# A change to a kernel

A Trainium2 kernel in Tile for eight cores. Each change is traced through the code before it is run; then its result is given, and at the end why.

## The inputs

From the reference program:

~~~python
kernel_name = 'mk_decoder_postln_d1_seqx_r8_268561'
~~~

The reference program's inputs, by name, type and shape, before any split over the cores:

~~~text
x: bfloat16 [16, 128, 256]
ctx_2048: bfloat16 [16, 128, 256]
L0_attn_Wq: bfloat16 [256, 256]
L0_attn_bq: bfloat16 [256]
L0_attn_Wk: bfloat16 [64, 256]
L0_attn_bk: bfloat16 [64]
L0_attn_Wv: bfloat16 [64, 256]
L0_attn_bv: bfloat16 [64]
L0_attn_Wo: bfloat16 [256, 256]
L0_attn_bo: bfloat16 [256]
L0_attn_q_gain: bfloat16 [16]
L0_xattn_time_decay: bfloat16 [256]
L0_xattn_time_first: bfloat16 [256]
L0_ffn_up_weight: bfloat16 [1024, 256]
L0_ffn_down_weight: bfloat16 [256, 1024]
L0_ffn_up_scale: bfloat16 [1024]
L0_ffn_down_scale: bfloat16 [256]
L0_ffn_output_scale: bfloat16 [1]
~~~

## The kernel

This version passes the check below.

~~~python
import numpy as np
import ml_dtypes
from concourse import mybir
from concourse.replica_groups import get_cc_xor_peer_info
BF = mybir.dt.bfloat16
F32 = mybir.dt.float32
ALU = mybir.AluOpType
ACTF = mybir.ActivationFunctionType
AX = mybir.AxisListType
BIG = -1.0e30
NEG = -1.0e38
def input_shard_spec():
    s = ("core_a", "core_b", "hbm")
    return {"x": (s, None, None), "ctx_2048": (s, None, None)}
def _consts():
    bf = ml_dtypes.bfloat16
    p = np.arange(128)
    inv = 1.0 / 10000.0 ** (np.arange(0, 16, 2, dtype=np.float32) / 16)
    fr = np.outer(p.astype(np.float32), inv).astype(np.float32)
    cos, sin = np.cos(fr), np.sin(fr)
    rope = np.zeros((128, 2, 20, 16), np.float32)
    rope[:, 0, :, :8] = cos[:, None]
    rope[:, 0, :, 8:] = cos[:, None]
    rope[:, 1, :, :8] = sin[:, None]
    rope[:, 1, :, 8:] = -sin[:, None]
    rope[:, :, 16:20] *= 4.0
    r = np.arange(64)
    im = np.zeros((128, 256), np.float32)
    im[:, 0:128] = np.eye(128)
    im[:, 128:192] = (p[:, None] % 64) == r[None]
    im[:, 192:256] = np.where((p[:, None] % 64) > r[None], BIG, 0.0)
    sel = np.zeros((8, 12, 128), np.float32)
    for pp in range(2):
        for gp in range(2):
            sel[pp * 4 + 2 * gp, pp * 2 + gp, 0:64] = 1.0
            sel[pp * 4 + 2 * gp + 1, pp * 2 + gp, 64:128] = 1.0
        for g in range(4):
            sel[pp * 4 + g, 4 + pp * 4 + g, :] = 1.0
    return {
        "im": im.astype(bf),
        "rope": rope.reshape(128, 640).astype(bf),
        "sel": sel.reshape(8, 1536).astype(bf),
    }
def kernel(tc, ins, outs):
    nc = tc.nc
    out = outs[0]
    cst = {k: nc.inline_tensor(v, name="c_" + k) for k, v in _consts().items()}
    V, S, G, T = nc.vector, nc.scalar, nc.gpsimd, nc.tensor
    ld, la, lg = nc.sync.dma_start, nc.scalar.dma_start, nc.gpsimd.dma_start
    inp = {k: v[:] for k, v in ins.items()}
    with tc.sbuf_pool(name="cp", bufs=1) as cp, tc.sbuf_pool(name="wk", bufs=2) as wk, \
            tc.psum_pool(name="ps", bufs=2) as ps, tc.manual_schedule():
        im = cp.tile([128, 256], BF, name="im")
        ident = im[:, 0:128]
        xt = cp.tile([128, 2, 256], BF, name="xt")
        ct = cp.tile([128, 2, 256], BF, name="ct")
        wq = cp.tile([128, 2, 256], BF, name="wq")
        wkv = cp.tile([128, 256], BF, name="wkv")
        wo = cp.tile([128, 2, 256], BF, name="wo")
        up = cp.tile([128, 8, 256], BF, name="up")
        dn = cp.tile([128, 2, 1024], BF, name="dn")
        rope = cp.tile([128, 2, 20, 16], BF, name="rope")
        sel = cp.tile([128, 12, 128], BF, name="sel")
        brow = cp.tile([128, 640], BF, name="brow")
        rows = cp.tile([4, 128], BF, name="rows")
        gain = cp.tile([128, 16], BF, name="gain")
        usb = cp.tile([128, 1024], BF, name="usb")
        dsb = cp.tile([128, 256], BF, name="dsb")
        osb = cp.tile([128, 1], BF, name="osb")
        chk = cp.tile([1, 272], BF, name="chk")
        big = cp.tile([1, 1], F32, name="big")
        tk = [cp.tile([128, 1088], BF, name=f"tk{b}") for b in range(2)]
        warm = cp.tile([128, 512], BF, name="warm")
        V.memset(warm[:], 0.0)
        V.memset(brow[:], 0.0)
        def spin(n, cols=512):
            pw = ps.tile([128, 512], F32, tag="sc", name="pw")
            for i in range(n):
                T.matmul(pw[:, 0:cols], lhsT=warm[:, 0:128], rhs=warm[:, 0:cols], start=True, stop=True)
        spin(6)
        ld(out=xt[:], in_=inp["x"].rearrange("b p d -> p b d"))
        la(out=wq[:], in_=inp["L0_attn_Wq"].rearrange("(t p) d -> p t d", p=128))
        lg(out=wkv[64:128, :], in_=inp["L0_attn_Wv"])
        ld(out=im[:], in_=cst["im"][:])
        la(out=wkv[0:64, :], in_=inp["L0_attn_Wk"])
        lg(out=brow[0:1, 256:320], in_=inp["L0_attn_bk"].unsqueeze(0))
        lg(out=brow[0:1, 320:384], in_=inp["L0_attn_bv"].unsqueeze(0))
        ld(out=brow[0:1, 0:256], in_=inp["L0_attn_bq"].unsqueeze(0))
        S.preload_act_table_set("natural_log_exp_and_others")
        ld(out=rope[:].rearrange("p a h d -> p (a h d)"), in_=cst["rope"][:])
        ld(out=gain[:], in_=inp["L0_attn_q_gain"].partition_broadcast(128))
        ld(out=chk[:, 0:16], in_=inp["L0_attn_q_gain"].unsqueeze(0))
        ld(out=chk[:, 16:272], in_=inp["L0_xattn_time_first"].unsqueeze(0))
        ld(out=wo[:], in_=inp["L0_attn_Wo"].rearrange("(t p) d -> p t d", p=128))
        ld(out=up[:], in_=inp["L0_ffn_up_weight"].rearrange("(t p) d -> p t d", p=128))
        ld(out=usb[:], in_=inp["L0_ffn_up_scale"].partition_broadcast(128))
        ld(out=dn[:], in_=inp["L0_ffn_down_weight"].rearrange("(t p) d -> p t d", p=128))
        ld(out=ct[:], in_=inp["ctx_2048"].rearrange("b p d -> p b d"))
        ld(out=dsb[:], in_=inp["L0_ffn_down_scale"].partition_broadcast(128))
        ones = cp.tile([128, 128], BF, name="ones")
        V.memset(ones[:], 1.0)
        eps = cp.tile([128, 2], F32, name="eps")
        V.memset(eps[:, 0:1], 16 * 1.1920929e-07)
        V.memset(eps[:, 1:2], 1e-5)
        nm = [cp.tile([128, 2, 128], BF, name=f"nm{b}") for b in range(2)]
        ka = [cp.tile([128, 4, 64], BF, name=f"ka{b}") for b in range(2)]
        kb = [cp.tile([128, 4, 128], BF, name=f"kb{b}") for b in range(2)]
        va = [cp.tile([128, 2, 2, 17], BF, name=f"va{b}") for b in range(2)]
        vb = [cp.tile([128, 4, 17], BF, name=f"vb{b}") for b in range(2)]
        V.memset(sel[:], 0.0)
        lg(out=sel[0:8].rearrange("p a k -> p (a k)"), in_=cst["sel"][:])
        for b in range(2):
            V.memset(nm[b][:], 0.0)
            V.memset(tk[b][:, 512:1088], 0.0)
            V.memset(kb[b][64:128, :, 0:64], 0.0)
            V.memset(va[b][:], 0.0)
            V.memset(va[b][0:64, :, 0, 16:17], 1.0)
            V.memset(va[b][64:128, :, 1, 16:17], 1.0)
            V.memset(vb[b][:, :, 16:17], 1.0)
        xT = [cp.tile([128, 2, 192], BF, name=f"xT{b}") for b in range(2)]
        wT = cp.tile([128, 2, 384], BF, name="wT")
        for b in range(2):
            pt = ps.tile([128, 2, 128], BF, tag="tp", name="pt")
            for t in range(2):
                T.transpose(pt[:, t, :], xt[:, b, t * 128:(t + 1) * 128], ident)
            V.tensor_copy(out=xT[b][:, :, 64:192], in_=pt[:])
            V.tensor_copy(out=xT[b][:, :, 0:64], in_=pt[:, :, 0:64])
        for t in range(2):
            pt = ps.tile([128, 384], BF, tag=("sc", "st")[t], name="pt")
            for e in range(2):
                T.transpose(pt[:, e * 128:(e + 1) * 128], wq[:, e, t * 128:(t + 1) * 128], ident)
            T.transpose(pt[:, 256:384], wkv[:, t * 128:(t + 1) * 128], ident)
            S.copy(out=wT[:, t, :], in_=pt[:])
        for b in range(2):
            for c in range(2):
                V.tensor_copy(out=tk[b][:, c * 512:c * 512 + 512].rearrange("p (j x) -> p j x", x=128)[:, :, 64:128],
                              in_=im[:, 128 + c * 64:192 + c * 64].unsqueeze(1).to_broadcast([128, 4, 64]))
        qkb = [cp.tile([128, 20, 16], BF, name=f"qkb{b}") for b in range(2)]
        pqs = []
        for b in range(2):
            pq = ps.tile([128, 448], F32, tag="acc", name="pq")
            T.matmul(pq[:, 0:384], lhsT=xT[b][:, 0, 64:192], rhs=wT[:, 0, :], start=True, stop=False)
            T.matmul(pq[:, 0:384], lhsT=xT[b][:, 1, 64:192], rhs=wT[:, 1, :], start=False, stop=False)
            T.matmul(pq[:, 0:384], lhsT=ones[:], rhs=brow[:, 0:384], start=False, stop=False)
            for t in range(2):
                T.matmul(pq[:, 384:448], lhsT=xT[b][:, t, 0:128], rhs=wT[:, t, 320:384], start=False, stop=False)
            T.matmul(pq[:, 384:448], lhsT=ones[:], rhs=brow[:, 320:384], start=False, stop=True)
            pqs.append(pq)
        def head_norm(b):
            pq = pqs[b]
            sq = wk.tile([128, 320], F32, name="sq")
            ss = wk.tile([128, 20], F32, name="ss")
            rr = wk.tile([128, 20], F32, name="rr")
            t1 = wk.tile([128, 20, 16], BF, name="t1")
            t2 = wk.tile([128, 20, 16], BF, name="t2")
            V.tensor_copy(out=qkb[b][:].rearrange("p h d -> p (h d)"), in_=pq[:, 0:320])
            S.activation(out=sq[:], in_=qkb[b][:].rearrange("p h d -> p (h d)"), func=ACTF.Square)
            G.tensor_mul(out=t2[:, :, 0:8], in0=qkb[b][:, :, 8:16], in1=rope[:, 1, :, 0:8])
            G.tensor_mul(out=t2[:, :, 8:16], in0=qkb[b][:, :, 0:8], in1=rope[:, 1, :, 8:16])
            yield
            V.tensor_mul(out=t1[:], in0=qkb[b][:], in1=rope[:, 0])
            yield
            V.tensor_reduce(out=ss[:], in_=sq[:].rearrange("p (h d) -> p h d", d=16), axis=AX.X, op=ALU.add)
            S.activation(out=rr[:], in_=ss[:], func=ACTF.Ln, bias=eps[:, 0:1])
            S.activation(out=rr[:], in_=rr[:], func=ACTF.Exp, scale=-0.5)
            yield
            V.tensor_add(out=t1[:], in0=t1[:], in1=t2[:])
            V.tensor_mul(
                out=tk[b][:, 512:1088].rearrange("p (g x) -> p g x", x=144)[:, :, 0:16],
                in0=t1[:, 16:20, :],
                in1=rr[:, 16:20].unsqueeze(2).to_broadcast([128, 4, 16]))
            V.tensor_mul(out=rr[:, 0:16], in0=rr[:, 0:16], in1=gain[:])
            V.tensor_mul(
                out=tk[b][:, 0:512].rearrange("p (j x) -> p j x", j=4)[:, :, 0:64]
                    .rearrange("p j (g d) -> p g j d", g=4),
                in0=t1[:, 0:16, :].rearrange("p (g j) d -> p g j d", g=4),
                in1=rr[:, 0:16].rearrange("p (g j) -> p g j", g=4).unsqueeze(3).to_broadcast([128, 4, 4, 16]))
            yield
        def v_copy(b):
            pq = pqs[b]
            S.copy(out=vb[b][:, :, 0:16], in_=pq[:, 320:384].rearrange("p (g d) -> p g d", d=16))
            for i in range(2):
                S.copy(out=va[b][i * 64:(i + 1) * 64, :, i, 0:16],
                       in_=pq[i * 64:(i + 1) * 64, 384:448].rearrange("p (a i d) -> p a i d", i=2, d=16)[:, :, i, :])
        qT = [cp.tile([128, 2, 4, 64], BF, name=f"qT{b}") for b in range(2)]
        def k_transpose(b):
            pk = ps.tile([128, 4, 128], BF, tag="tp", name="pk")
            for g in range(4):
                T.transpose(pk[:, g, :], tk[b][:, 512 + g * 128:640 + g * 128], ident)
            cpy = S.copy if b else V.tensor_copy
            cpy(out=ka[b][:], in_=pk[:, :, 0:64])
            cpy(out=kb[b][:, :, 64:128], in_=pk[:, :, 64:128])
            V.tensor_copy(out=kb[b][0:64, :, 0:64], in_=ka[b][0:64, :, :])
        def q_transpose(b):
            pj = ps.tile([128, 4, 128], BF, tag="tp", name="pj")
            for j in range(4):
                T.transpose(pj[:, j, :], tk[b][:, j * 128:(j + 1) * 128], ident)
            S.copy(out=qT[b][:].rearrange("p c j q -> p j c q"), in_=pj[:].rearrange("p j (c q) -> p j c q", c=2))
        def layernorm(src, dst, act):
            st = wk.tile([128, 6], F32, tag="st6", name="st")
            mv = wk.tile([128, 2], F32, tag="mv", name="mv")
            rs = wk.tile([128, 3], F32, tag="rs", name="rs")
            V.bn_stats(out=st[:], in_=src)
            V.bn_aggr(out=mv[:], in_=st[:])
            S.activation(out=rs[:, 0:1], in_=mv[:, 1:2], func=ACTF.Ln, bias=eps[:, 1:2])
            S.activation(out=rs[:, 0:1], in_=rs[:, 0:1], func=ACTF.Exp, scale=-0.5)
            yield
            if act:
                V.tensor_scalar_mul(out=rs[:, 1:2], in0=mv[:, 0:1], scalar1=-1.0)
                S.activation(out=rs[:, 2:3], in_=rs[:, 1:2], func=ACTF.Identity, scale=rs[:, 0:1])
                S.activation(out=dst, in_=src, func=ACTF.Identity, scale=rs[:, 0:1], bias=rs[:, 2:3])
            else:
                V.tensor_scalar(out=dst, in0=src, scalar1=mv[:, 0:1], scalar2=rs[:, 0:1],
                                op0=ALU.subtract, op1=ALU.mult)
        x1 = [cp.tile([128, 256], BF, name=f"x1{b}") for b in range(2)]
        woT = cp.tile([128, 2, 256], BF, name="woT")
        def attention(b):
            pa_ = ps.tile([128, 2, 4, 64], F32, tag="sc", name="pa_")
            for p in range(2):
                T.matmul(pa_[:, p], lhsT=qT[b][:, 0, 2 * p:2 * p + 2, :], rhs=ka[b][:], start=True, stop=True)
            V.tensor_reduce(out=nm[b][:, 0, 0:8].rearrange("p (a g) -> p a g", a=2), in_=pa_[:], axis=AX.X,
                            op=ALU.max, negate=True)
            yield
            pb0 = ps.tile([128, 4, 128], F32, tag="sc", name="pb0")
            T.matmul(pb0[:], lhsT=qT[b][:, 1, 0:2, :], rhs=kb[b][:], start=True, stop=True)
            V.tensor_reduce(out=nm[b][:, 1, 0:4], in_=pb0[:], axis=AX.X, op=ALU.max, negate=True)
            yield
            for part in ("sc", "st"):
                if part == "st":
                    pst = ps.tile([128, 2, 4, 64], F32, tag="st", name="pst")
                    for gp in range(2):
                        T.matmul(pst[:, gp], lhsT=ka[b][:, 2 * gp:2 * gp + 2, :], rhs=qT[b][:, 0],
                                 start=(gp == 0), stop=False)
                else:
                    pb1 = ps.tile([128, 4, 128], F32, tag="sc", name="pb1")
                    T.matmul(pb1[:], lhsT=qT[b][:, 1, 2:4, :], rhs=kb[b][:], start=True, stop=True)
                    V.tensor_reduce(out=nm[b][:, 1, 4:8], in_=pb1[:], axis=AX.X, op=ALU.max, negate=True)
                yield
            pm = ps.tile([128, 128], BF, tag="tp", name="pm")
            mt0 = wk.tile([128, 128], BF, tag="mt0", name="mt0")
            T.transpose(pm[:], nm[b][:, 0, :], ident)
            S.copy(out=mt0[:], in_=pm[:])
            psb = [ps.tile([128, 2, 4, 64], F32, tag="st", name="psb0")]
            for i in range(2):
                T.matmul(psb[0][:, i], lhsT=kb[b][:, i, :], rhs=qT[b][:, 1], start=(i == 0), stop=False)
            for gp in range(2):
                for p in range(2):
                    T.matmul(pst[:, gp, 2 * p:2 * p + 2, :], lhsT=sel[:, p * 2 + gp, :], rhs=mt0[:],
                             start=False, stop=(gp == 1 and p == 1))
            pe = wk.tile([128, 2, 4, 64], BF, tag="pea", name="pe")
            S.activation(out=pe[:], in_=pst[:], func=ACTF.Exp)
            yield
            pm = ps.tile([128, 128], BF, tag="tp", name="pm")
            mt1 = wk.tile([128, 128], BF, tag="mt1", name="mt1")
            T.transpose(pm[:], nm[b][:, 1, :], ident)
            S.copy(out=mt1[:], in_=pm[:])
            yield
            pes = []
            for gp in range(2):
                if gp:
                    psb.append(ps.tile([128, 2, 4, 64], F32, tag="st", name="psb1"))
                    for i in range(2):
                        T.matmul(psb[gp][:, i], lhsT=kb[b][:, 2 * gp + i, :], rhs=qT[b][:, 1], start=(i == 0), stop=False)
                for i in range(2):
                    for p in range(2):
                        T.matmul(psb[gp][:, i, 2 * p:2 * p + 2, :], lhsT=sel[:, 4 + p * 4 + 2 * gp + i, :], rhs=mt1[:],
                                 start=False, stop=(i == 1 and p == 1))
                pb = wk.tile([128, 2, 4, 64], BF, tag=f"peb{gp}", name="pb")
                S.activation(out=pb[:], in_=psb[gp][:], func=ACTF.Exp)
                pes.append(pb)
                yield
            po = ps.tile([128, 2, 2, 4, 17], F32, tag="acc", name="po")
            for gp in range(2):
                for p in range(2):
                    T.matmul(po[:, 0, p, 2 * gp:2 * gp + 2, :], lhsT=pe[:, gp, 2 * p:2 * p + 2, :],
                             rhs=va[b][:, gp], start=True, stop=True)
            for gp in range(2):
                for i in range(2):
                    for p in range(2):
                        T.matmul(po[:, 1, p, 2 * gp + i, :], lhsT=pes[gp][:, i, 2 * p:2 * p + 2, :],
                                 rhs=vb[b][:, 2 * gp + i, :], start=True, stop=True)
            pov = po[:].rearrange("q c p g d -> q (c p g) d")
            rec = wk.tile([128, 16], F32, name="rec")
            V.reciprocal(out=rec[:], in_=pov[:, :, 16])
            on = wk.tile([128, 2, 128], BF, name="on")
            V.tensor_mul(out=on[:].rearrange("q c (h d) -> q (c h) d", d=16), in0=pov[:, :, 0:16],
                         in1=rec[:].unsqueeze(2).to_broadcast([128, 16, 16]))
            yield
            pa = ps.tile([128, 256], F32, tag="acc", name="pa")
            T.matmul(pa[:], lhsT=ident, rhs=xt[:, b, :], start=True, stop=False)
            T.matmul(pa[:], lhsT=ones[:], rhs=brow[:, 384:640], start=False, stop=False)
            pt = ps.tile([128, 2, 128], BF, tag="tp", name="pt")
            for c in range(2):
                T.transpose(pt[:, :, c * 64:(c + 1) * 64], on[:, c, :], ident)
            oT = wk.tile([128, 2, 128], BF, name="oT")
            S.copy(out=oT[:], in_=pt[:])
            T.matmul(pa[:], lhsT=oT[:, 0, :], rhs=woT[:, 0, :], start=False, stop=False)
            T.matmul(pa[:], lhsT=oT[:, 1, :], rhs=woT[:, 1, :], start=False, stop=True)
            yield
            yield from layernorm(pa[:], x1[b][:], False)
            yield
        upT = cp.tile([128, 2, 8, 128], BF, name="upT")
        dnT = cp.tile([128, 8, 256], BF, name="dnT")
        dsc = cp.tile([128, 256], BF, name="dsc")
        def prep_up():
            for t in range(2):
                for hh in range(2):
                    pt = ps.tile([128, 4, 128], BF, tag="st", name="pt")
                    for i in range(4):
                        T.transpose(pt[:, i, :], up[:, hh * 4 + i, t * 128:(t + 1) * 128], ident)
                    sl = upT[:, t, hh * 4:hh * 4 + 4, :]
                    S.activation(out=sl, in_=pt[:], func=ACTF.Sign)
                    G.tensor_mul(out=sl, in0=sl, in1=usb[:, hh * 512:hh * 512 + 512].rearrange("p (a b) -> p a b", a=4))
                    yield
        def prep_dn():
            G.tensor_mul(out=dsc[:], in0=dsb[:], in1=osb[:].to_broadcast([128, 256]))
            for hh in range(4):
                pt = ps.tile([128, 2, 256], BF, tag="st", name="pt")
                for i in range(2):
                    for t in range(2):
                        h = hh * 2 + i
                        T.transpose(pt[:, i, t * 128:(t + 1) * 128], dn[:, t, h * 128:(h + 1) * 128], ident)
                sl = dnT[:, hh * 2:hh * 2 + 2, :]
                S.activation(out=sl, in_=pt[:], func=ACTF.Sign)
                G.tensor_mul(out=sl, in0=sl, in1=dsc[:].unsqueeze(1).to_broadcast([128, 2, 256]))
                yield
        ctT = [cp.tile([128, 2, 128], BF, name=f"ctT{b}") for b in range(2)]
        cols = cp.tile([128, 4], F32, name="cols")
        edec = cp.tile([128, 2], F32, name="edec")
        ccp = cp.tile([128, 2], F32, name="ccp")
        ccn = cp.tile([128, 2], F32, name="ccn")
        wneg = cp.tile([128, 2, 128], F32, name="wneg")
        G.memset(wneg[:], 0.0)
        def prep_ct():
            for b in range(2):
                pt = ps.tile([128, 2, 128], BF, tag="tp", name="pt")
                for t in range(2):
                    T.transpose(pt[:, t, :], ct[:, b, t * 128:(t + 1) * 128], ident)
                V.tensor_copy(out=ctT[b][:], in_=pt[:])
        def prep_decay():
            G.memset(every[1][:, 1:, :], 0.0)
            pt = ps.tile([128, 4], BF, tag="tp", name="pt")
            T.transpose(pt[:], rows[:], ident[0:4, 0:4])
            S.copy(out=cols[:], in_=pt[:])
            S.activation(out=edec[:], in_=cols[:, 0:2], func=ACTF.Exp)
            G.tensor_sub(out=ccp[:], in0=edec[:], in1=cols[:, 2:4])
            G.tensor_sub(out=ccn[:], in0=cols[:, 2:4], in1=edec[:])
            for t in range(2):
                G.tensor_scalar(out=wneg[:, t, :], in0=wneg[:, t, :], scalar1=edec[:, t:t + 1], scalar2=-1.0,
                                op0=ALU.add, op1=ALU.mult)
                G.memset(wneg[:, t, 127:128], NEG)
        wop = cp.tile([128, 2, 2, 128], BF, name="wop")
        def permute_wo():
            for e in range(2):
                for a in range(2):
                    G.tensor_copy(out=wop[:, e, :, a * 64:a * 64 + 64].rearrange("p x (g d) -> p x g d", g=4),
                                  in_=wo[:, e, :].rearrange("p (g a x d) -> p a x g d", g=4, a=2, x=2)[:, a])
        def prep_wo():
            for jj in range(2):
                pt = ps.tile([128, 256], BF, tag="st", name="pt")
                for e in range(2):
                    T.transpose(pt[:, e * 128:(e + 1) * 128], wop[:, e, jj, :], ident)
                S.copy(out=woT[:, jj, :], in_=pt[:])
        x2 = [cp.tile([128, 256], BF, name=f"x2{b}") for b in range(2)]
        z = [cp.tile([128, 257], F32, name=f"z{b}") for b in range(2)]
        ab = [cp.tile([128, 2, 258], BF, name=f"ab{b}") for b in range(2)]
        for b in range(2):
            G.memset(z[b][:, 0:1], NEG)
            G.memset(ab[b][:, :, 0:2], 0.0)
        def wkv_layer(b):
            vT = ctT[b][:].rearrange("p t s -> p (t s)")
            pt = ps.tile([128, 256], BF, tag="tp", name="pt")
            for t in range(2):
                T.transpose(pt[:, t * 128:(t + 1) * 128], x1[b][:, t * 128:(t + 1) * 128], ident)
            V.tensor_tensor_scan(out=z[b][:, 1:257], data0=pt[:], data1=wneg[:].rearrange("p t s -> p (t s)"),
                                 initial=NEG, op0=ALU.max, op1=ALU.add)
            d1 = wk.tile([128, 256], F32, name="d1")
            V.tensor_sub(out=d1[:], in0=z[b][:, 0:256], in1=pt[:])
            yield
            m1 = wk.tile([128, 2, 256], F32, name="m1")
            m2 = wk.tile([128, 2, 256], F32, name="m2")
            V.tensor_scalar_min(out=m1[:, 0, :], in0=d1[:], scalar1=0.0)
            V.tensor_scalar(out=m1[:, 1, :], in0=d1[:], scalar1=0.0, scalar2=-1.0, op0=ALU.max, op1=ALU.mult)
            ex = wk.tile([128, 2, 256], BF, name="ex")
            ey = wk.tile([128, 2, 256], BF, name="ey")
            for t in range(2):
                sl = slice(t * 128, (t + 1) * 128)
                S.activation(out=m2[:, 0, sl], in_=d1[:, sl], func=ACTF.Relu, bias=ccn[:, t:t + 1], scale=-1.0)
            S.activation(out=ex[:], in_=m1[:], func=ACTF.Exp)
            yield
            for t in range(2):
                sl = slice(t * 128, (t + 1) * 128)
                S.activation(out=m2[:, 1, sl], in_=d1[:, sl], func=ACTF.Relu, bias=ccp[:, t:t + 1])
            S.activation(out=ey[:], in_=m2[:], func=ACTF.Exp, scale=-1.0)
            ev = wk.tile([128, 256], BF, name="ev")
            ew = wk.tile([128, 256], BF, name="ew")
            V.tensor_tensor_scan(out=ab[b][:, 0, 2:258], data0=ex[:, 0, :], data1=ex[:, 1, :], initial=0.0,
                                 op0=ALU.mult, op1=ALU.add)
            V.tensor_mul(out=ev[:], in0=ex[:, 1, :], in1=vT)
            V.tensor_tensor_scan(out=ab[b][:, 1, 2:258], data0=ex[:, 0, :], data1=ev[:], initial=0.0,
                                 op0=ALU.mult, op1=ALU.add)
            G.tensor_mul(out=ew[:], in0=ey[:, 1, :], in1=vT)
            yield
            nd = wk.tile([128, 2, 256], BF, name="nd")
            rc = wk.tile([128, 256], F32, name="rc")
            rb = wk.tile([128, 256], BF, name="rb")
            V.tensor_mul(out=nd[:, 0, :], in0=ab[b][:, 0, 1:257], in1=ey[:, 0, :])
            V.tensor_add(out=nd[:, 0, :], in0=nd[:, 0, :], in1=ey[:, 1, :])
            S.activation(out=rc[:], in_=nd[:, 0, :], func=ACTF.Ln)
            S.activation(out=rb[:], in_=rc[:], func=ACTF.Exp, scale=-1.0)
            V.tensor_mul(out=nd[:, 1, :], in0=ab[b][:, 1, 1:257], in1=ey[:, 0, :])
            V.tensor_add(out=nd[:, 1, :], in0=nd[:, 1, :], in1=ew[:])
            pa = ps.tile([128, 256], F32, tag="acc", name="pa")
            T.matmul(pa[:], lhsT=ident, rhs=x1[b][:], start=True, stop=False)
            yield
            y = wk.tile([128, 256], BF, name="y")
            V.tensor_mul(out=y[:], in0=nd[:, 1, :], in1=rb[:])
            for t in range(2):
                T.matmul(pa[:, t * 128:(t + 1) * 128], lhsT=y[:, t * 128:(t + 1) * 128], rhs=ident,
                         start=False, stop=(t == 1))
            yield
            yield from layernorm(pa[:], x2[b][:], False)
            yield
        lg(out=brow[0:1, 384:640], in_=inp["L0_attn_bo"].unsqueeze(0))
        lg(out=rows[0:2, :], in_=inp["L0_xattn_time_decay"].rearrange("(a p) -> a p", p=128))
        lg(out=rows[2:4, :], in_=inp["L0_xattn_time_first"].rearrange("(a p) -> a p", p=128))
        lg(out=osb[:], in_=inp["L0_ffn_output_scale"].partition_broadcast(128))
        mine = [cp.tile([128, 256], BF, name=f"mine{b}") for b in range(2)]
        every = [cp.tile([128, 8, 256], BF, name=f"every{b}") for b in range(2)]
        def ffn_layer(b):
            pt = ps.tile([128, 2, 128], BF, tag="tp", name="pt")
            for t in range(2):
                T.transpose(pt[:, t, :], x2[b][:, t * 128:(t + 1) * 128], ident)
            xT2 = wk.tile([128, 2, 128], BF, name="xT2")
            V.tensor_copy(out=xT2[:], in_=pt[:])
            pa = ps.tile([128, 256], F32, tag="acc", name="pa")
            T.matmul(pa[:], lhsT=ident, rhs=x2[b][:], start=True, stop=False)
            yield
            hd = wk.tile([128, 8, 128], BF, name="hd")
            phs = []
            for hh in range(2):
                ph = ps.tile([128, 4, 128], F32, tag=("sc", "st")[hh], name="ph")
                for i in range(4):
                    h = hh * 4 + i
                    T.matmul(ph[:, i, :], lhsT=upT[:, 0, h, :], rhs=xT2[:, 0, :], start=True, stop=False)
                    T.matmul(ph[:, i, :], lhsT=upT[:, 1, h, :], rhs=xT2[:, 1, :], start=False, stop=True)
                phs.append(ph)
            S.activation(out=hd[:, 0:4, :], in_=phs[0][:], func=ACTF.Relu)
            yield
            V.tensor_scalar_max(out=hd[:, 4:8, :], in0=phs[1][:], scalar1=0.0)
            yield
            for h in range(8):
                T.matmul(pa[:], lhsT=hd[:, h, :], rhs=dnT[:, h, :], start=False, stop=(h == 7))
            yield
            yield from layernorm(pa[:], mine[b][:], False)
            yield
        def bound():
            V.tensor_reduce(out=big[:], in_=chk[:], axis=AX.X, op=ALU.max, apply_absolute_value=True)
        def emit(order, gens, once):
            for name in order.split():
                if name[0] == "s":
                    spin(int(name[1:]))
                elif name in once:
                    once.pop(name)()
                else:
                    next(gens[name], None)
            assert not once and all(next(g, 0) == 0 for g in gens.values())
        emit("""
            wp hn0 hn0 wo hn1 hn0 bd pu pu hn1 hn0 hn1 k0 q0 pu pu hn1 v0 v1 k1 q1
        """, {"pu": prep_up(), "hn0": head_norm(0), "hn1": head_norm(1)},
            {"v0": lambda: v_copy(0), "v1": lambda: v_copy(1), "k0": lambda: k_transpose(0), "bd": bound,
             "k1": lambda: k_transpose(1), "q0": lambda: q_transpose(0), "q1": lambda: q_transpose(1),
             "wo": prep_wo, "wp": permute_wo})
        flag = nc.values_load(big[:].bitcast(mybir.dt.int32), min_val=0, max_val=0x7fffffff)
        def rest():
            gens = {"pd": prep_dn()}
            for b in range(2):
                gens.update({f"a{b}": attention(b), f"w{b}": wkv_layer(b), f"f{b}": ffn_layer(b)})
            emit("""
                a0 a0 a0 a0 a0
                a1 dc a0 a0 a0 a1 a1 ct a0 a1 a1 a0 a1 a1 a0 a1 a0 a1 w0 a1 w0 a1 w0 pd pd a1
                w0 w1 pd w0 w1 w0 w1 pd w0 s6 f0 w1 f0 w1 f0 w1 f0 w1 s3 f1 f0 f1 f0 f1 f1 f1 f1
            """, gens, {"dc": prep_decay, "ct": prep_ct})
        with tc.If(flag < 0x41400000, preferred_fallthrough_block=True) as cmp:
            rest()
        with cmp.Else():
            rest()
        with tc.collective(replica_groups=[list(range(8))], shared_outs=[every[0][:], every[1][:]], sems=2) as cc_:
            inc = cc_.remote_dma_broadcast_einops(every[0][:], mine[0][:], remote_sem=cc_.sems[0],
                                                  repeat="R p f -> S p R f")
            cc_.wait_inc(cc_.sems[0], inc, acquire=[every[0][:]])
            for arm in tc.SwitchCoreId([mybir.EngineType.Pool], n=128):
                rank = arm.logical % 8
                base = arm.logical - rank
                if rank:
                    to = get_cc_xor_peer_info(arm.logical, rank, node_id_4=arm.node_id_4)
                    cc_.remote_dma(every[1][:, rank, :], mine[1][:], remote_sem=cc_.sems[1], pid=to.peer_pid,
                                   routing_id=to.peer_routing_id, dma_engine_mask=to.peer_dma_mask)
                else:
                    total = sum(bin(get_cc_xor_peer_info(base + r, r, node_id_4=arm.node_id_4).peer_dma_mask).count("1")
                                for r in range(1, 8))
                    cc_.wait_inc(cc_.sems[1], total, acquire=[every[1][:, 1:, :]])
        view = out[:].rearrange("(r b) p d -> b p r d", b=2)
        for h in range(2):
            (nc.sync, nc.scalar)[h].dma_start(out=view[0, :, 4 * h:4 * h + 4, :], in_=every[0][:, 4 * h:4 * h + 4, :])
        nc.sync.dma_start(out=view[1, :, 0, :], in_=mine[1][:])
        nc.sync.dma_start(out=view[1, :, 1:5, :], in_=every[1][:, 1:5, :])
        nc.scalar.dma_start(out=view[1, :, 5:8, :], in_=every[1][:, 5:8, :])
~~~

## The check

Each version is built for the chip and then run in the instruction-level simulator with its race detector on. The run must end, and the outputs must be finite and agree with the reference within bounds. A version can fail by a data race, a semaphore race, a deadlock, NaN or inf, wrong values, a read of memory that it has not written, or a refusal by the build. The simulator fills memory that was never written with NaN and refuses most reads of bytes that still belong to an earlier tile. Tile gives a tile its slot at its first write; tiles of one tag take their slots in the order in which the code first writes them, while other ready work may be reordered; a deadlock over slots is found when the kernel is built. The race detector takes semaphore waits and drains, with what follows from them, as order. Queue order serves between TensorE's matmuls and transposes, except in the row-tile case below; on another engine it does not order a compute instruction's write after an earlier compute instruction's read, whatever the distance. It also counts as data races, when nothing orders them, two engines on one PSUM bank and 32-partition quadrant, reads included; two matmuls from different row tiles of one tiling mode into one bank and quadrant; and two Pool instructions in which different Q7 cores both read or both write the same 16 partitions, the cores being counted from each operand's start partition. A wait on an engine's compute instruction covers its earlier compute instructions. Most reads of SBUF or PSUM bytes last written under another tensor's name are refused, padding included.

## Change 1, to the kernel above

~~~diff
--- before.py
+++ after.py
@@ -9,6 +9,7 @@
 AX = mybir.AxisListType
 BIG = -1.0e30
 NEG = -1.0e38
+BOUND_BITS = 0x41400000
 def input_shard_spec():
     s = ("core_a", "core_b", "hbm")
     return {"x": (s, None, None), "ctx_2048": (s, None, None)}
@@ -82,6 +83,8 @@
         la(out=wq[:], in_=inp["L0_attn_Wq"].rearrange("(t p) d -> p t d", p=128))
         lg(out=wkv[64:128, :], in_=inp["L0_attn_Wv"])
         ld(out=im[:], in_=cst["im"][:])
+        ld(out=chk[:, 0:16], in_=inp["L0_attn_q_gain"].unsqueeze(0))
+        ld(out=chk[:, 16:272], in_=inp["L0_xattn_time_first"].unsqueeze(0))
         la(out=wkv[0:64, :], in_=inp["L0_attn_Wk"])
         lg(out=brow[0:1, 256:320], in_=inp["L0_attn_bk"].unsqueeze(0))
         lg(out=brow[0:1, 320:384], in_=inp["L0_attn_bv"].unsqueeze(0))
@@ -89,8 +92,6 @@
         S.preload_act_table_set("natural_log_exp_and_others")
         ld(out=rope[:].rearrange("p a h d -> p (a h d)"), in_=cst["rope"][:])
         ld(out=gain[:], in_=inp["L0_attn_q_gain"].partition_broadcast(128))
-        ld(out=chk[:, 0:16], in_=inp["L0_attn_q_gain"].unsqueeze(0))
-        ld(out=chk[:, 16:272], in_=inp["L0_xattn_time_first"].unsqueeze(0))
         ld(out=wo[:], in_=inp["L0_attn_Wo"].rearrange("(t p) d -> p t d", p=128))
         ld(out=up[:], in_=inp["L0_ffn_up_weight"].rearrange("(t p) d -> p t d", p=128))
         ld(out=usb[:], in_=inp["L0_ffn_up_scale"].partition_broadcast(128))
@@ -125,6 +126,7 @@
                 T.transpose(pt[:, t, :], xt[:, b, t * 128:(t + 1) * 128], ident)
             V.tensor_copy(out=xT[b][:, :, 64:192], in_=pt[:])
             V.tensor_copy(out=xT[b][:, :, 0:64], in_=pt[:, :, 0:64])
+        V.tensor_reduce(out=big[:], in_=chk[:], axis=AX.X, op=ALU.max, apply_absolute_value=True)
         for t in range(2):
             pt = ps.tile([128, 384], BF, tag=("sc", "st")[t], name="pt")
             for e in range(2):
@@ -269,6 +271,8 @@
                 S.activation(out=pb[:], in_=psb[gp][:], func=ACTF.Exp)
                 pes.append(pb)
                 yield
+            yield from finish_attention(b, pe, pes)
+        def finish_attention(b, pe, pes):
             po = ps.tile([128, 2, 2, 4, 17], F32, tag="acc", name="po")
             for gp in range(2):
                 for p in range(2):
@@ -293,12 +297,27 @@
             for c in range(2):
                 T.transpose(pt[:, :, c * 64:(c + 1) * 64], on[:, c, :], ident)
             oT = wk.tile([128, 2, 128], BF, name="oT")
-            S.copy(out=oT[:], in_=pt[:])
+            V.tensor_copy(out=oT[:], in_=pt[:])
             T.matmul(pa[:], lhsT=oT[:, 0, :], rhs=woT[:, 0, :], start=False, stop=False)
             T.matmul(pa[:], lhsT=oT[:, 1, :], rhs=woT[:, 1, :], start=False, stop=True)
             yield
             yield from layernorm(pa[:], x1[b][:], False)
             yield
+        def bounded_attention(b):
+            es = []
+            for part in range(3):
+                tag = ("sc", "st", "sc")[part]
+                pst = ps.tile([128, 2, 4, 64], F32, tag=tag, name="pst")
+                for i in range(2):
+                    if part == 0:
+                        T.matmul(pst[:, i], lhsT=ka[b][:, 2 * i:2 * i + 2, :], rhs=qT[b][:, 0], start=True, stop=True)
+                    else:
+                        T.matmul(pst[:, i], lhsT=kb[b][:, 2 * part - 2 + i, :], rhs=qT[b][:, 1], start=True, stop=True)
+                pe = wk.tile([128, 2, 4, 64], BF, tag=f"fpe{part}", name="pe")
+                S.activation(out=pe[:], in_=pst[:], func=ACTF.Exp)
+                es.append(pe)
+                yield
+            yield from finish_attention(b, es[0], es[1:])
         upT = cp.tile([128, 2, 8, 128], BF, name="upT")
         dnT = cp.tile([128, 8, 256], BF, name="dnT")
         dsc = cp.tile([128, 256], BF, name="dsc")
@@ -331,6 +350,10 @@
         ccn = cp.tile([128, 2], F32, name="ccn")
         wneg = cp.tile([128, 2, 128], F32, name="wneg")
         G.memset(wneg[:], 0.0)
+        wdec = cp.tile([128, 2, 130], F32, name="wdec")
+        unr = cp.tile([128, 2], F32, name="unr")
+        fdec = cp.tile([128, 2], F32, name="fdec")
+        G.memset(wdec[:], 0.0)
         def prep_ct():
             for b in range(2):
                 pt = ps.tile([128, 2, 128], BF, tag="tp", name="pt")
@@ -349,6 +372,15 @@
                 G.tensor_scalar(out=wneg[:, t, :], in0=wneg[:, t, :], scalar1=edec[:, t:t + 1], scalar2=-1.0,
                                 op0=ALU.add, op1=ALU.mult)
                 G.memset(wneg[:, t, 127:128], NEG)
+        def bounded_decay():
+            G.memset(every[1][:, 1:, :], 0.0)
+            pt = ps.tile([128, 4], BF, tag="tp", name="pt")
+            T.transpose(pt[:], rows[:], ident[0:4, 0:4])
+            S.activation(out=edec[:], in_=pt[:, 0:2], func=ACTF.Exp)
+            S.mul(out=unr[:], in_=pt[:, 2:4], mul=-1.0)
+            S.activation(out=fdec[:], in_=edec[:], func=ACTF.Exp, scale=-1.0)
+            for t in range(2):
+                G.tensor_scalar_add(out=wdec[:, t, 1:129], in0=wdec[:, t, 1:129], scalar1=fdec[:, t:t + 1])
         wop = cp.tile([128, 2, 2, 128], BF, name="wop")
         def permute_wo():
             for e in range(2):
@@ -421,6 +453,48 @@
             yield
             yield from layernorm(pa[:], x2[b][:], False)
             yield
+        exq = [cp.tile([128, 2, 130], BF, name=f"exq{b}") for b in range(2)]
+        evq = [cp.tile([128, 2, 130], BF, name=f"evq{b}") for b in range(2)]
+        st2 = [cp.tile([128, 2, 2, 130], BF, name=f"st2{b}") for b in range(2)]
+        for b in range(2):
+            G.memset(exq[b][:], 0.0)
+            G.memset(evq[b][:], 0.0)
+        def bounded_wkv(b):
+            pt = ps.tile([128, 2, 128], BF, tag="tp", name="pt")
+            for t in range(2):
+                T.transpose(pt[:, t, :], x1[b][:, t * 128:(t + 1) * 128], ident)
+            ek = wk.tile([128, 2, 128], BF, tag="ek", name="ek")
+            ev = wk.tile([128, 2, 128], BF, tag="evf", name="ev")
+            for t in range(2):
+                S.activation(out=exq[b][:, t, 1:129], in_=pt[:, t, :], func=ACTF.Exp, bias=unr[:, t:t + 1])
+            S.activation(out=ek[:], in_=pt[:], func=ACTF.Exp)
+            yield
+            flat = wdec[:].rearrange("p t s -> p (t s)")
+            V.tensor_mul(out=evq[b][:, :, 1:129], in0=exq[b][:, :, 1:129], in1=ctT[b][:])
+            V.tensor_tensor_scan(out=st2[b][:, 0].rearrange("p t s -> p (t s)"), data0=flat,
+                                 data1=exq[b][:].rearrange("p t s -> p (t s)"), initial=0.0, op0=ALU.mult, op1=ALU.add)
+            G.tensor_mul(out=ev[:], in0=ek[:], in1=ctT[b][:])
+            yield
+            den = wk.tile([128, 2, 128], BF, tag="den", name="den")
+            num = wk.tile([128, 2, 128], BF, tag="num", name="num")
+            rc = wk.tile([128, 2, 128], F32, tag="frc", name="rc")
+            rb = wk.tile([128, 2, 128], BF, tag="frb", name="rb")
+            V.tensor_add(out=den[:], in0=st2[b][:, 0, :, 0:128], in1=ek[:])
+            S.activation(out=rc[:], in_=den[:], func=ACTF.Ln)
+            S.activation(out=rb[:], in_=rc[:], func=ACTF.Exp, scale=-1.0)
+            V.tensor_tensor_scan(out=st2[b][:, 1].rearrange("p t s -> p (t s)"), data0=flat,
+                                 data1=evq[b][:].rearrange("p t s -> p (t s)"), initial=0.0, op0=ALU.mult, op1=ALU.add)
+            V.tensor_add(out=num[:], in0=st2[b][:, 1, :, 0:128], in1=ev[:])
+            pa = ps.tile([128, 256], F32, tag="acc", name="pa")
+            T.matmul(pa[:], lhsT=ident, rhs=x1[b][:], start=True, stop=False)
+            yield
+            y = wk.tile([128, 2, 128], BF, tag="fy", name="y")
+            V.tensor_mul(out=y[:], in0=num[:], in1=rb[:])
+            for t in range(2):
+                T.matmul(pa[:, t * 128:(t + 1) * 128], lhsT=y[:, t, :], rhs=ident, start=False, stop=(t == 1))
+            yield
+            yield from layernorm(pa[:], x2[b][:], False)
+            yield
         lg(out=brow[0:1, 384:640], in_=inp["L0_attn_bo"].unsqueeze(0))
         lg(out=rows[0:2, :], in_=inp["L0_xattn_time_decay"].rearrange("(a p) -> a p", p=128))
         lg(out=rows[2:4, :], in_=inp["L0_xattn_time_first"].rearrange("(a p) -> a p", p=128))
@@ -454,9 +528,13 @@
             yield
             yield from layernorm(pa[:], mine[b][:], False)
             yield
-        def bound():
-            V.tensor_reduce(out=big[:], in_=chk[:], axis=AX.X, op=ALU.max, apply_absolute_value=True)
-        def emit(order, gens, once):
+        def emit(order, attn, wkv_, decay):
+            gens = {"pu": prep_up(), "pd": prep_dn()}
+            for b in range(2):
+                gens.update({f"hn{b}": head_norm(b), f"a{b}": attn(b), f"w{b}": wkv_(b), f"f{b}": ffn_layer(b)})
+            once = {"v0": lambda: v_copy(0), "v1": lambda: v_copy(1), "k0": lambda: k_transpose(0),
+                    "k1": lambda: k_transpose(1), "q0": lambda: q_transpose(0), "q1": lambda: q_transpose(1),
+                    "wo": prep_wo, "wp": permute_wo, "dc": decay, "ct": prep_ct}
             for name in order.split():
                 if name[0] == "s":
                     spin(int(name[1:]))
@@ -465,26 +543,19 @@
                 else:
                     next(gens[name], None)
             assert not once and all(next(g, 0) == 0 for g in gens.values())
-        emit("""
-            wp hn0 hn0 wo hn1 hn0 bd pu pu hn1 hn0 hn1 k0 q0 pu pu hn1 v0 v1 k1 q1
-        """, {"pu": prep_up(), "hn0": head_norm(0), "hn1": head_norm(1)},
-            {"v0": lambda: v_copy(0), "v1": lambda: v_copy(1), "k0": lambda: k_transpose(0), "bd": bound,
-             "k1": lambda: k_transpose(1), "q0": lambda: q_transpose(0), "q1": lambda: q_transpose(1),
-             "wo": prep_wo, "wp": permute_wo})
         flag = nc.values_load(big[:].bitcast(mybir.dt.int32), min_val=0, max_val=0x7fffffff)
-        def rest():
-            gens = {"pd": prep_dn()}
-            for b in range(2):
-                gens.update({f"a{b}": attention(b), f"w{b}": wkv_layer(b), f"f{b}": ffn_layer(b)})
+        with tc.If(flag < BOUND_BITS, preferred_fallthrough_block=True) as cmp:
             emit("""
-                a0 a0 a0 a0 a0
+                wp hn0 hn0 wo hn1 hn0 pu pu hn1 hn0 hn1 k0 q0 pu a0 v0 a0 hn1 a0 k1 pu q1 v1 a0 dc
+                a1 a0 a1 a0 a1 a0 ct a1 w0 a1 pd w0 a1 w0 a1 w0 pd w1 w0 w1 w0 w1 f0 w1 f0 pd w1 f0 w1 pd
+                f0 f0 f1 f0 f1 f1 f1 f1 f1
+            """, bounded_attention, bounded_wkv, bounded_decay)
+        with cmp.Else():
+            emit("""
+                wp hn0 hn0 wo hn1 hn0 pu pu hn1 hn0 hn1 k0 q0 pu pu hn1 v0 v1 a0 a0 k1 a0 q1 a0 a0
                 a1 dc a0 a0 a0 a1 a1 ct a0 a1 a1 a0 a1 a1 a0 a1 a0 a1 w0 a1 w0 a1 w0 pd pd a1
-                w0 w1 pd w0 w1 w0 w1 pd w0 s6 f0 w1 f0 w1 f0 w1 f0 w1 s3 f1 f0 f1 f0 f1 f1 f1 f1
-            """, gens, {"dc": prep_decay, "ct": prep_ct})
-        with tc.If(flag < 0x41400000, preferred_fallthrough_block=True) as cmp:
-            rest()
-        with cmp.Else():
-            rest()
+                w0 w1 pd w0 w1 w0 w1 pd w0 f0 w1 f0 w1 f0 w1 f0 w1 f1 f0 f1 f0 f1 f1 f1 f1
+            """, attention, wkv_layer, prep_decay)
         with tc.collective(replica_groups=[list(range(8))], shared_outs=[every[0][:], every[1][:]], sems=2) as cc_:
             inc = cc_.remote_dma_broadcast_einops(every[0][:], mine[0][:], remote_sem=cc_.sems[0],
                                                   repeat="R p f -> S p R f")
~~~

### Trace

1. The hunks, in order.
   - `BOUND_BITS` names 0x41400000, which is 12.0 as fp32.
   - Two `chk` loads move up the sync queue.
   - The reduce into `big` moves to just after the xT copies, and `bound` goes.
   - `finish_attention` is split out of `attention`, and the `oT` copy moves from S to V.
   - `bounded_attention` is new: PSUM tags sc, st, sc and SBUF tags fpe0..2.
   - New tiles are `wdec`, `unr`, `fdec`, `exq`, `evq` and `st2`. New functions are `bounded_decay` and `bounded_wkv`.
   - `emit` builds all its generators itself. Head norm, transposes and `prep_up` now run inside both arms, and the spins after the first go.

2. Flag. `chk[:, 0:16]` and `chk[:, 16:272]` cover all 272 columns of `chk` by DMA before the reduce reads `chk[:]`. `big` is written before `values_load`. The absolute maximum has its sign bit clear, so the integer comparison orders like the float one. This closes.

3. Bounded generator counts, since the closing assert needs each generator exhausted.
   - `head_norm` has 4 yields. hn0 appears 2+1+1 times and hn1 four times.
   - `prep_up` has 4 yields: pu pu, then pu after q0, then pu after k1.
   - `bounded_attention` has 3 yields, plus `finish_attention`'s on, pa, layernorm and last, making 7. a0 appears 4 times on the first line and 3 on the second; a1 appears 7 times.
   - `bounded_wkv` has 4 plus 2, so 6. w0 appears 4+2 times, w1 6 times.
   - `ffn_layer` has 6. f0 appears 3+2+1 times and f1 1+5.
   - pd appears 4 times, all before the fourth f0, which reads `dnT`.
   - Every once-name (wp, wo, k0, k1, q0, q1, v0, v1, dc, ct) appears once.

4. Else counts. `attention` has 8+4 = 12 yields; a0 appears 5+7 times and a1 9+3. `wkv_layer` has 7; w0 appears 3+4 times and w1 3+4. f0 and f1 appear 6 times each, pd 4, pu 4, hn0 and hn1 4 each. The assert holds in both arms.

5. Acc slots in the bounded arm, bufs=2. pq0 and pq1 are numbers 1 and 2. Number 3 is po at the fourth a0, after hn0 is finished and v0 has read pq0. Number 4 is pa at the fifth a0, after v1 and the fourth hn1. Number 5 is po of a1, after po of a0 was read. Number 6 is pa of a1, after a0's seventh step. Number 7 is w0's pa at its third step, after po of a1 was read. Number 8 is w1's pa, after a1's seventh step. Number 9 is f0's pa, after w0's sixth. Number 10 is f1's pa, after w1's sixth. No cycle within the arm.

6. Do `pqs` tiles crossing the `tc.If` make one? pq0 and pq1 are written before the If and last read in either arm, while po inside the first arm takes pq0's slot and the Else code, traced later, reads pq0 again. At run time only one arm executes, and on either path the reads of pq precede po. If the builder ties a release to accessors in both arms, the first arm would wait on the second and the build would report a slot deadlock. Here the printed lines do not decide it. This stays open as the main risk.

7. Other slots in the bounded arm. Each sc, st and tp tile is written and consumed within a single step, except the second `ph` (st), read at f's third step. Between f0's second and third steps one st tile is taken by pd, and it goes to the other slot. At the fourth pd the `ph` read is already traced. fpe tiles of b=0 are last read at a0's fourth step, before a1's first. Closed.

8. Is the bounded attention right? `pst[:, i]` holds 256 fp32 columns, two halves filling one 2 KiB bank. Both matmuls use `start=True, stop=True`. The Trainium skill's PSUM page states that the second `first_mm` clears bits and not data, and nothing accumulates afterwards, so the first half survives. Indices: part 1 reads kb groups 0 and 1, part 2 reads 2 and 3, and `es[1:]` is indexed by gp and i to match. The mask rides in rows 64..127 of ka and kb, so masked scores are about -1e30 and exp gives 0. kb[64:128, :, 0:64] is zero, leaving the first 64 keys visible to the second query half. With q and k normalised and the k rope scaled by 4, a score is at most 4 × 12 = 48; exp(48) is about 7e20, finite in bf16 and fp32. The row maximum cancels in `rec`.

9. Bounded WKV algebra. The old form reduces to A_t = e^{-w}A_{t-1} + e^{k_t}, with output (A_{t-1} + e^{u+k}v) over the same without v. The new one scales numerator and denominator by e^{-u}: `exq` is exp(k-u) and `ek` is exp(k). The ratio is unchanged.

10. Scan by hand, 260 columns. Column 0: 0·0+0 = 0. Column 1: f·0 + e^{k0-u} = A_0. Column 127 is A_126. Column 129: `wdec` and `exq` are both zero there, giving 0; column 130 likewise. `st2[..., 0:128]` is therefore A_{t-1} for each t, in both halves. `wdec[:, t, 1:129]` becomes 0 + fdec = exp(-exp(decay)), applied once on the executed path. k is a layernorm output, at most about 16, and |u| < 12, so exp stays below e^28. den is positive, so Ln is finite.

11. Writers before reads. exq and evq are fully zeroed by `G.memset` before the If, then columns 1:129 are rewritten. st2 is fully written by each scan. `unr` and `fdec` are written in dc, ahead of w0. ctT is written at ct, ahead of w0. `every[1]` is zeroed in both decay functions. `brow[0:1, 384:640]`, `rows` and `osb` are loaded before `emit`.

12. Engine legality. Pool operands (`wdec`, `fdec`, `ek`, `ctT`, `ev`) are all SBUF from partition 0, so each Q7 core keeps its own rows. In `bounded_decay` and `bounded_wkv` the PSUM reads of `pt` are on S; the `oT` copy reads `pt` from PSUM on V as bf16, which reads allow. No new Vector instruction takes two PSUM tensors, and all operands start in quadrant 0. New SBUF tiles are about 1 KiB a partition each or less, far from the limit.

13. Removed waits. Only spins and `bound` went; the spins write a private tile that nobody reads. x2, mine and `every` keep their collective order after the If.

14. Weighing: arithmetic, counts and slots on each path hold. The riskiest new access is the pair of pq tiles held into both arms; within an arm, "v0 ... v1 a0" precedes the first po. What remains is a possible slot deadlock at build. The forecast is a pass, with that doubt.

Verdict before the run: it passes the check (chance of passing: 69 in 100).

### Result

The version deadlocked.

~~~text
concourse.bass_interp.DeadlockException: Deadlock detected!
Tile po_416 (needed by I-417, InstMatmult from kernel.py::279) is waiting for a slot of tag 'acc' of pool 'ps' (bufs=2); all of that tag's slots are held by pq_215, pq_222.
If the tiles on a line above must be live at the same time, raise bufs= for their tag or give some of them another tag.
Core 0, ins I-418, InstMatmult from kernel.py::279 deadlocked waiting for instruction I-417, InstMatmult from kernel.py::279 to start in instruction I-418
Core 0, ins I-419, InstMatmult from kernel.py::279 deadlocked waiting for instruction I-418, InstMatmult from kernel.py::279 to start in instruction I-419
Core 0, ins I-421, InstMatmult from kernel.py::284 deadlocked waiting for instruction I-418, InstMatmult from kernel.py::279 to start in instruction I-421
Core 0, ins I-421, InstMatmult from kernel.py::284 deadlocked waiting for instruction I-420, InstMatmult from kernel.py::279 to start in instruction I-421
Core 0, ins I-421, InstMatmult from kernel.py::284 deadlocked waiting for instruction I-419, InstMatmult from kernels/tile_own_3
~~~

## Trying a fix

Step 6 named this fault: `po_416` waits for an `acc` slot while `pq_215` and `pq_222` hold both, because reads of `pq` traced in the Else arm keep them unreleased. One repair is to end all `pq` reads before `tc.If`; a larger `bufs` would not fit PSUM, whose eight banks are all taken.

~~~diff
--- before.py
+++ after.py
@@ -149,6 +149,6 @@
             T.matmul(pq[:, 384:448], lhsT=ones[:], rhs=brow[:, 320:384], start=False, stop=True)
             pqs.append(pq)
+            V.tensor_copy(out=qkb[b][:].rearrange("p h d -> p (h d)"), in_=pq[:, 0:320])
         def head_norm(b):
-            pq = pqs[b]
             sq = wk.tile([128, 320], F32, name="sq")
             ss = wk.tile([128, 20], F32, name="ss")
@@ -156,5 +156,4 @@
             t1 = wk.tile([128, 20, 16], BF, name="t1")
             t2 = wk.tile([128, 20, 16], BF, name="t2")
-            V.tensor_copy(out=qkb[b][:].rearrange("p h d -> p (h d)"), in_=pq[:, 0:320])
             S.activation(out=sq[:], in_=qkb[b][:].rearrange("p h d -> p (h d)"), func=ACTF.Square)
             G.tensor_mul(out=t2[:, :, 0:8], in0=qkb[b][:, :, 8:16], in1=rope[:, 1, :, 0:8])
@@ -185,4 +184,6 @@
                 S.copy(out=va[b][i * 64:(i + 1) * 64, :, i, 0:16],
                        in_=pq[i * 64:(i + 1) * 64, 384:448].rearrange("p (a i d) -> p a i d", i=2, d=16)[:, :, i, :])
+        for b in range(2):
+            v_copy(b)
         qT = [cp.tile([128, 2, 4, 64], BF, name=f"qT{b}") for b in range(2)]
         def k_transpose(b):
@@ -533,5 +534,5 @@
             for b in range(2):
                 gens.update({f"hn{b}": head_norm(b), f"a{b}": attn(b), f"w{b}": wkv_(b), f"f{b}": ffn_layer(b)})
-            once = {"v0": lambda: v_copy(0), "v1": lambda: v_copy(1), "k0": lambda: k_transpose(0),
+            once = {"k0": lambda: k_transpose(0),
                     "k1": lambda: k_transpose(1), "q0": lambda: q_transpose(0), "q1": lambda: q_transpose(1),
                     "wo": prep_wo, "wp": permute_wo, "dc": decay, "ct": prep_ct}
@@ -547,5 +548,5 @@
         with tc.If(flag < BOUND_BITS, preferred_fallthrough_block=True) as cmp:
             emit("""
-                wp hn0 hn0 wo hn1 hn0 pu pu hn1 hn0 hn1 k0 q0 pu a0 v0 a0 hn1 a0 k1 pu q1 v1 a0 dc
+                wp hn0 hn0 wo hn1 hn0 pu pu hn1 hn0 hn1 k0 q0 pu a0 a0 hn1 a0 k1 pu q1 a0 dc
                 a1 a0 a1 a0 a1 a0 ct a1 w0 a1 pd w0 a1 w0 a1 w0 pd w1 w0 w1 w0 w1 f0 w1 f0 pd w1 f0 w1 pd
                 f0 f0 f1 f0 f1 f1 f1 f1 f1
@@ -553,5 +554,5 @@
         with cmp.Else():
             emit("""
-                wp hn0 hn0 wo hn1 hn0 pu pu hn1 hn0 hn1 k0 q0 pu pu hn1 v0 v1 a0 a0 k1 a0 q1 a0 a0
+                wp hn0 hn0 wo hn1 hn0 pu pu hn1 hn0 hn1 k0 q0 pu pu hn1 a0 a0 k1 a0 q1 a0 a0
                 a1 dc a0 a0 a0 a1 a1 ct a0 a1 a1 a0 a1 a1 a0 a1 a0 a1 w0 a1 w0 a1 w0 pd pd a1
                 w0 w1 pd w0 w1 w0 w1 pd w0 f0 w1 f0 w1 f0 w1 f0 w1 f1 f0 f1 f0 f1 f1 f1 f1
~~~

All three kinds of read of `pq`, the `qkb` copy and the `vb` and `va` copies, now precede the branch, so both `acc` slots are free for `po`. The arms read SBUF tiles with their own slots, and every generator keeps its yields. The other PSUM tags have no tile crossing the `tc.If`. The remaining risk is a fault in the new bounded arithmetic or its scan that the deadlock hid; the printed steps give no sign of one. Chance of passing: 85 in 100.

The patched version passed the check.

The run confirms that with every `pq` read ahead of `tc.If` the build orders both arms and the check passes; the patched version was not run on a chip. The patch cures the fault for the check. It gives up placing the `qkb`, `vb` and `va` copies among the steps of the arms; the rest of head norm and the bounded path stay as the change made them.

## Why change 1 failed

Step 6's open question is decided by a rule of Tile: the release of a tile depends on all its accessors, and an If block is scheduled as one unit. Accessors in the Else arm therefore count, although only one arm executes. Before the change, the first `emit` held every `hn` and `v` step and stood ahead of `values_load` and the If, so no `acc` tile crossed into an arm.

On a chip. The build stops while the instructions are being ordered, so no program exists and nothing reaches a chip.

The trace in hindsight. Step 6 found the place and the very mechanism, but left it open: "the printed lines do not decide it." With Tile's release rule they do, since `emit` is called once per arm with `hn0`, `v0` and the rest. The step also argued from run time, "only one arm executes", while slots are given out over the trace as it is ordered at build time.

Step 5's "No cycle within the arm" counted `pq` as released at the first arm's own reads, so the slots it gave numbers 3 and 4 were not free. Step 14 repeated that with "arithmetic, counts and slots on each path hold". Its order "v0 ... v1 a0" is true of both lists, but it leaves out the reads of the other arm. The patched version makes the count of step 5 good by ending those reads before the branch.

To carry over. When a tile of a rotating pool is written before an If and accessed in one of its arms, count the tile as holding its slot through the whole If, the Else arm included, and check whether an arm needs more slots of that tag than remain.
